# A change to a kernel

A Trainium2 kernel in Tile. Each change is traced through the code before it is run; then its result is given, and at the end why.

## The inputs

The reference program's inputs, by name, type and shape:

~~~text
x: float32 [4, 64, 64, 128]
L0_conv_cv1_w: float32 [64, 64]
L0_conv_cv1_g: float32 [64]
L0_conv_cv1_b: float32 [64]
L0_conv_in_proj_w: float32 [256, 64]
L0_conv_dw_w: float32 [3, 3, 1, 128]
L0_conv_dw_b: float32 [128]
L0_conv_x_proj_w: float32 [4, 36, 128]
L0_conv_dt_w: float32 [4, 128, 4]
L0_conv_dt_b: float32 [4, 128]
L0_conv_A_logs: float32 [512, 16]
L0_conv_Ds: float32 [512]
L0_conv_ln_g: float32 [128]
L0_conv_ln_b: float32 [128]
L0_conv_out_proj_w: float32 [64, 128]
L0_conv_cv2_w: float32 [64, 64]
L0_conv_cv2_g: float32 [64]
L0_conv_cv2_b: float32 [64]
L0_conv_bn0_g: float32 [64]
L0_conv_bn0_b: float32 [64]
L0_conv_c1_w: float32 [3, 3, 64, 64]
L0_conv_c1_b: float32 [64]
L0_conv_bn1_g: float32 [64]
L0_conv_bn1_b: float32 [64]
L0_conv_c2_w: float32 [3, 3, 64, 64]
L0_conv_c2_b: float32 [64]
L0_conv_bn2_g: float32 [64]
L0_conv_bn2_b: float32 [64]
L0_conv_c3_w: float32 [64, 64]
L0_conv_c3_b: float32 [64]
L0_conv_cv_w: float32 [64, 64]
L0_conv_cv_g: float32 [64]
L0_conv_cv_b: float32 [64]
L0_conv_cv3_w: float32 [128, 128]
L0_conv_cv3_g: float32 [128]
L0_conv_cv3_b: float32 [128]
L1_conv_ln1_w: float32 [128]
L1_conv_ln1_b: float32 [128]
L1_conv_in_proj_w: float32 [128, 512]
L1_conv_conv_w: float32 [256, 1, 3, 3]
L1_conv_conv_b: float32 [256]
L1_conv_x_proj_w: float32 [4, 40, 256]
L1_conv_dt_w: float32 [4, 256, 8]
L1_conv_dt_b: float32 [4, 256]
L1_conv_A_log: float32 [1024, 16]
L1_conv_Ds: float32 [1024]
L1_conv_onorm_w: float32 [256]
L1_conv_onorm_b: float32 [256]
L1_conv_out_proj_w: float32 [256, 128]
L1_conv_ln2_w: float32 [128]
L1_conv_ln2_b: float32 [128]
L1_conv_fc1_w: float32 [128, 512]
L1_conv_fc1_b: float32 [512]
L1_conv_fc2_w: float32 [512, 128]
L1_conv_fc2_b: float32 [128]
L2_conv_ln1_w: float32 [128]
L2_conv_ln1_b: float32 [128]
L2_conv_ln2_w: float32 [128]
L2_conv_ln2_b: float32 [128]
L2_conv_rel_pos: float32 [9, 8]
L2_conv_d_w1: float32 [392, 128]
L2_conv_d_b1: float32 [128]
L2_conv_d_w2: float32 [128, 1]
L2_conv_d_b2: float32 [1]
L2_conv_r_w1: float32 [392, 128]
L2_conv_r_b1: float32 [128]
L2_conv_r_w2: float32 [128, 1]
L2_conv_r_b2: float32 [1]
L2_conv_v_w: float32 [128, 128]
L2_conv_v_b: float32 [128]
L2_conv_o_w: float32 [128, 128]
L2_conv_o_b: float32 [128]
L2_conv_eml_gamma: float32 [1]
L2_conv_eml_lam: float32 [1]
L2_conv_eml_bias: float32 [1]
L3_conv_qkv_w: float32 [128, 384]
L3_conv_qkv_b: float32 [384]
L3_conv_proj_w: float32 [128, 128]
L3_conv_proj_b: float32 [128]
L3_conv_rpb: float32 [4, 13, 13]
L3_conv_g1_w: float32 [128, 64]
L3_conv_g1_b: float32 [64]
L3_conv_g2_w: float32 [64, 1]
L3_conv_g2_b: float32 [1]
~~~

## The kernel

This version passes the check below. Parts that the changes do not touch are left out, as marked.

~~~python
from contextlib import ExitStack
import numpy as np
import concourse.bass as bass
import concourse.tile as tile
from concourse import mybir
from concourse.masks import make_identity
F32 = mybir.dt.float32
BF16 = mybir.dt.bfloat16
AF = mybir.ActivationFunctionType
ALU = mybir.AluOpType
AX = mybir.AxisListType
PSUM = bass.MemoryType.PSUM
DRAM = bass.MemoryType.DRAM
P = 128
H = 64
HW = 64
L = HW * HW
T = 512
NCH = L // T
ROWS = T // HW
NS = 16
ND = 4
NG = 16
TS = 1024
HALVES = TS // T
NSTEP = L // TS
# ... lines 27 to 30 left out
def image(t):
    return t.rearrange("p (r w) -> p r w", w=HW)
def chunk(c):
    return slice(c * T, (c + 1) * T)
class Consts:
    def __init__(self, tc, pool, d_gather, d_spread):
        nc = tc.nc
        gather = pool.tile([P, 56], F32, name="gather")
        nc.sync.dma_start(out=gather, in_=d_gather)
        self.gather = [gather[:, 24 - 8 * jj : 56 - 8 * jj] for jj in range(4)]
        self.spread = pool.tile([96, 4, P], BF16, name="spread")
        with tc.tile_pool(name="spread32", bufs=1) as tmp:
            spread = tmp.tile([96, 4, P], F32, name="spread32")
            nc.sync.dma_start(out=spread, in_=d_spread)
            nc.vector.tensor_copy(self.spread, spread)
        self.ident = pool.tile([P, P], F32, name="ident")
        make_identity(nc, self.ident)
        self.ones128 = pool.tile([P, P], F32, name="ones128")
        nc.vector.memset(self.ones128, 1.0 / 128.0)
        self.cen128 = pool.tile([P, P], F32, name="cen128")
        nc.vector.tensor_sub(self.cen128, self.ident, self.ones128)
        self.cen256 = pool.tile([P, P], F32, name="cen256")
        self.neg256 = pool.tile([P, P], F32, name="neg256")
        nc.vector.memset(self.neg256, -1.0 / 256.0)
        nc.vector.tensor_add(self.cen256, self.ident, self.neg256)
        self.eps = pool.tile([P, 1], F32, name="eps")
        nc.vector.memset(self.eps, EPS)
class Counted:
    def __init__(self, engine, plan, kind):
        self.engine, self.plan, self.kind = engine, plan, kind
    def __getattr__(self, name):
        call = getattr(self.engine, name)
        kind = self.kind
        def counted(*args, **kw):
            out = kw.get("out", args[0] if args else None)
            if kind == "PE":
                lhs, rhs = args[1:3]
                us = (4.0e-3 if rhs.dtype == F32 else 1.0e-3) * columns(rhs) * columns(lhs) / P
            elif kind == "ACT":
                us = 1.3 if name == "preload_act_table_set" else 0.2 + 0.85e-3 * columns(out)
                if kw.get("func", args[2] if len(args) > 2 else None) in (AF.Silu, AF.Gelu):
                    us += 1.3
            else:
                us = (1.0e-3 if name.startswith("tensor_scalar") else 2.3e-3) * columns(out)
            self.plan.enter(kind, us)
            return call(*args, **kw)
# ... lines 77 to 83 stand in the diff
FOUR_LANDING = 12.0
ROWS_LANDING = 14.0
class Plan:
    def __init__(self, nc):
        self.nc = nc
# ... lines 89 to 94 stand in the diff
        self.vector, self.sync = nc.vector, nc.sync
    def enter(self, kind, us):
# ... lines 97 to 103 stand in the diff
        else:
            issue()
    def flush(self, *chains):
        posted, self.posted, held = self.posted, [], set()
        for chain, due, issue in posted:
            if chain in chains or due <= self.now and chain not in held:
                issue()
# ... lines 111 to 117 stand in the diff
        at["PE"] = max(at["PE"], self.now) + 1.1
# ... lines 119 to 130 stand in the diff
            kind = "ACT" if what == "TAB" else what
            start = max(plan.at[kind], self.ready)
            if start + USUAL[what] > plan.now + UNIT + SLACK[kind] + more:
                return False
# ... lines 135 to 145 stand in the diff
            self.next, landed = self.next
            self.ready = max(self.ready, landed)
        return True
class ScanWeights:
    def __init__(self, tc, pool, layer, d_xp, d_dtw, d_av):
        nc = tc.nc
        self.layer, self.nct, self.rank = layer, TILES[layer], RANKS[layer]
        nct, rank = self.nct, self.rank
        self.nc, self.pool, self.d_xp, self.d_dtw = nc, pool, d_xp, d_dtw
        n = ND * nct * NG
        av = pool.tile([P, n + 2 * ND * nct], F32, name=f"av{layer}")
        nc.sync.dma_start(out=av, in_=d_av)
        self.a = av[:, 0:n]
        nc.scalar.activation(self.a, self.a, AF.Exp)
        nc.vector.tensor_scalar_mul(self.a, self.a, -1.0)
        self.dtb = av[:, n : n + ND * nct].rearrange("p (k t) -> p k t", k=ND)
        ds = av[:, n + ND * nct :].rearrange("p (t k) -> p t k", t=nct)
        self.dsum = pool.tile([P, nct], F32, name=f"dsum{layer}")
        nc.vector.reduce_sum(self.dsum, ds, axis=AX.X)
    def load(self):
        nct, most = self.nct, max(TILES)
        tile = self.pool.tile([P, most * ND * (H + P)], F32, name="xpdt", tag="xpdt", bufs=1)
        self.xp = tile[:, 0 : nct * ND * H].rearrange("p (t k h) -> p t k h", t=nct, k=ND)
        at = most * ND * H
        self.dtw = tile[:, at : at + ND * nct * P].rearrange("p (k c) -> p k c", k=ND)
        self.nc.sync.dma_start(out=self.xp, in_=self.d_xp)
        for i in range(HALVES):
            self.nc.sync.dma_start(out=self.dtw[i * H : i * H + self.rank], in_=self.d_dtw)
class Task:
    def __init__(self, W, b, ct, first, xcd, yd):
        self.W, self.b, self.ct, self.xcd, self.yd = W, b, ct, xcd, yd
        self.first = first
        self.x_done = False
        self.xc, self.xdd, self.prepared, self.states, self.y = [], {}, {}, {}, None
        self.steps = [
            (k, c) for k in range(ND) for c in (reversed(range(NSTEP)) if k >= 2 else range(NSTEP))
        ]
NU = ND * NSTEP * NG
AHEAD = 22
class Scans:
    def __init__(self, tc, C, pool, psum, dram, tasks, plan):
        self.tc, self.nc, self.C, self.plan = tc, tc.nc, C, plan
        self.pool, self.psum, self.dram, self.tasks = pool, psum, dram, tasks
        self.live, self.later = {}, []
    @staticmethod
    def half(i):
        return slice(i * T, (i + 1) * T)
    @staticmethod
    def view(t, k, c, part, parts):
        n = TS // parts
        at = c * TS + part * n
        if k % 2 == 0:
            return image(t[:, at : at + n])
        return t.rearrange("p (h w) -> p w h", w=HW)[:, at // HW : (at + n) // HW, :]
# ... lines 200 to 206 stand in the diff
            return
        self.plan.flush("side")
        t.xc = [self.pool.tile([P, L], F32, name=f"xc{i}", tag=f"xc{i}", bufs=1) for i in range(t.W.nct)]
        for c in range(NSTEP):
            for i, xc in enumerate(t.xc):
                cols = slice(c * TS, (c + 1) * TS)
                self.nc.sync.dma_start(out=xc[:, cols], in_=t.xcd[i][:, cols])
                yield
    def prepare(self, t, step):
        nc, W, half, post = self.plan, t.W, self.half, self.plan.post
        begin = self.plan.now
        k, c = t.steps[step]
        R = W.rank
        rows = R + 2 * NS
        xd = self.tile("xd", 1, shape=(P, T))
        if t.first is None:
            xdd = t.xdd[step] = self.dram.tile(
                [rows, TS], F32, name="xdd", tag=f"xdd{W.layer}", bufs=(4, 2 * len(t.steps))[W.layer]
            )
            ps = self.bank()
            for ti in range(W.nct):
                for i in range(HALVES):
                    nc.tensor.matmul(
                        image(ps[i * H : (i + 1) * H, :]),
                        W.xp[:, ti, k, :],
                        self.view(t.xc[ti], k, c, i, HALVES),
                        start=ti == 0,
                        stop=ti == W.nct - 1,
                    )
                yield "PE" if ti + 1 < W.nct else "ACT"
            nc.scalar.copy(xd, ps)
            def store_xd():
                for i in range(HALVES):
                    nc.sync.dma_start(out=xdd[:, half(i)], in_=xd[i * H : i * H + rows, :])
            post("prep", store_xd)
            ready = max(self.plan.done, self.plan.now) + LANDING
            yield "PE"
        else:
            xdd, ready = t.first.xdd[step], begin
            for i in range(HALVES):
                nc.sync.dma_start(out=xd[i * H : i * H + R, :], in_=xdd[0:R, half(i)])
# ... lines 248 to 254 stand in the diff
            post("rep", lambda i=i: repeat(i), max(begin + free * UNIT, ready))
        bias = W.dtb[:, k, t.ct : t.ct + 1]
        delta, low = self.tile("delta", 1), self.tile("low", 1)
        for i in range(HALVES):
            ps = self.bank()
            nc.tensor.matmul(
                ps,
                W.dtw[i * H : i * H + R, k, t.ct * P : (t.ct + 1) * P],
                xd[i * H : i * H + R, :],
                start=True,
                stop=True,
            )
            yield "ACT"
            nc.scalar.activation(low[:, half(i)], ps, AF.Abs, bias=bias)
            nc.scalar.activation(delta[:, half(i)], ps, AF.Relu, bias=bias)
            yield "PE" if i + 1 < HALVES else "ACT"
# ... lines 271 to 276 left out
        parts = self.tile("parts", 1, shape=(P, 3, TS), dtype=BF16)
        nc.scalar.copy(parts[:, 0, :], delta)
        nc.gpsimd.tensor_mul(image(low), image(delta), self.view(t.xc[t.ct], k, c, 0, 1))
        yield "POOL"
        t.x_done = step == len(t.steps) - 1
        dud = out["du"] = self.dram.tile([P, TS], F32, name="dud", tag="dud", bufs=3)
        post("prep", lambda: nc.sync.dma_start(out=dud, in_=low))
        nc.gpsimd.tensor_sub(delta, delta, parts[:, 0, :])
        yield "ACT"
        nc.scalar.copy(parts[:, 1, :], delta)
        yield "POOL"
        nc.gpsimd.tensor_sub(parts[:, 2, :], delta, parts[:, 1, :])
        def own(part, j):
            if j == part == 0:
                out["delta"] = self.tile("dp", 2, shape=(96, 4, TS), dtype=BF16)
            nc.sync.dma_start(
                out=out["delta"][32 * part : 32 * part + 32, j, :], in_=parts[32 * j : 32 * j + 32, part, :]
            )
        for i in range(12):
            j, part = divmod(i, 3)
            post("rep", lambda part=part, j=j: own(part, j), begin + (9 + 0.7 * i) * UNIT)
        yield ""
# ... lines 299 to 305 stand in the diff
        t, step, jj, j, g = self.unit(u)
        if g == 0:
            self.plan.flush("prep")
        dud = t.prepared[step]["du"]
        dub = self.live["dub", u] = self.tile("dub", 5)
        src = bass.AP(dud.tensor, dud.offset + 8 * g * TS, [[0, NS], [TS, 8], [1, TS]])
# ... lines 312 to 318 stand in the diff
        dp = t.prepared[step]["delta"]
        da = self.live["da", u] = self.psum.tile([P, TS], F32, name="da", tag="da", bufs=2)
        for i in range(HALVES):
            cols = self.half(i)
            self.nc.tensor.matmul(da[:, cols], self.C.spread[:, jj, :], dp[:, j, cols], start=True, stop=True)
        at = (t.steps[step][0] * t.W.nct + t.ct) * NG + g
        self.nc.scalar.activation(da, da, AF.Exp, scale=t.W.a[:, at : at + 1])
# ... lines 326 to 389 stand in the diff
        first.W.load()
        for _ in self.fetch(first):
            pass
# ... lines 393 to 415 stand in the diff
                    pass
                self.plan.flush("prep", "rep")
            if rest == 0 and 0 < ahead < total // NG:
                n, step = divmod(ahead, NU // NG)
                if step == 0 and self.tasks[n].W is not self.tasks[n - 1].W:
                    self.tasks[n].W.load()
                if step == 0 and fetched < n:
# ... lines 423 to 429 stand in the diff
            next(fetch, None)
            while (pieces.count < rest - 1 or pieces.fits()) and pieces.step():
                pass
            if u >= 0:
                n, i = divmod(u, NU)
                if self.later:
                    self.later.pop(0)()
# ... lines 437 to 443 stand in the diff
class Side:
    def __init__(self, tc, C, pool, psum, dram, x_in, d0, d1, plan):
        self.tc, self.nc, self.C = tc, plan, C
        self.storing, self.free = set(), {}
        self.pool, self.psum, self.dram = pool, psum, dram
        nc = self.nc
        self.fold = self.tile("fold", shape=(P, 32))
        nc.vector.tensor_copy(self.fold, C.ident[:, 0:32])
        for i in range(1, 4):
            nc.vector.tensor_add(self.fold, self.fold, C.ident[:, 32 * i : 32 * i + 32])
        self.x0 = x_in
        nb = x_in.shape[0]
        self.x1 = dram.tile([nb, P, L], F32, name="x1")
        self.x2 = dram.tile([nb, P, L], F32, name="x2")
        self.d0a, self.d0b, d_v0 = d0
        self.v0 = self.tile("v0", tag="v0", shape=(P, d_v0.shape[1]))
        nc.sync.dma_start(out=self.v0, in_=d_v0)
        d_wa, d_wb, d_v1 = d1
        self.v1 = self.tile("v1", tag="v1", shape=(P, d_v1.shape[1]))
# ... lines 463 to 467 left out
        self.cb = self.tile("cb", shape=(P, 2))
# ... lines 469 to 478 left out
        self.bias1 = self.tile("bias1", tag="bias1", shape=(P, 8))
        self.w1a = dram.tile([P, 512], F32, name="w1a")
        self.w1b = dram.tile([P, 1280], F32, name="w1b")
        ps = self.bank()
# ... lines 483 to 488 left out
        ps = self.bank()
# ... lines 490 to 497 left out
        self.xcd, self.yd = {}, {}
        for b in range(nb):
            for layer in range(2):
                for ct in range(TILES[layer]):
                    key = layer, b, ct
                    self.xcd[key] = dram.tile([P, L], F32, name=f"xcd{layer}{b}{ct}")
                    self.yd[key] = dram.tile([P, L], F32, name=f"yd{layer}{b}{ct}")
                    self.xid[key] = dram.tile([P, L], F32, name=f"xid{layer}{b}{ct}")
                    self.szd[key] = dram.tile([P, L], F32, name=f"szd{layer}{b}{ct}")
            self.catd[b] = dram.tile([H, L], F32, name=f"catd{b}")
            self.ld[b] = [dram.tile([H, L], F32, name=f"ld{b}{i}") for i in range(2)]
    def tile(self, name, tag=None, shape=(P, T), bufs=1):
        if (tag or name) in self.storing:
# ... lines 511 to 516 stand in the diff
        if self.nc.running:
            self.free[tag] = max(self.nc.done, self.nc.now) + LANDING
        self.nc.post("side", lambda: self.nc.sync.dma_start(out=out, in_=in_))
    def flush(self):
        self.nc.flush("side")
        self.storing.clear()
    def when(self, hint, tag):
        return hint, self.free.get(tag, 0.0)
    def weights(self, src):
        self.flush()
        wt = self.tile("wts", shape=(P, 1280))[:, 0 : src.shape[1]]
        self.nc.sync.dma_start(out=wt, in_=src)
        return wt
    def act(self, out, in_, func, **kw):
        self.nc.scalar.activation(out, in_, func, **kw)
        if self.nc.running:
            self.nc.scalar.preload_act_table_set("natural_log_exp_and_others")
    def fetch(self, name, src):
        t = self.tile(name, bufs=2)
        self.nc.sync.dma_start(out=t, in_=src)
        self.landed = self.nc.now + LANDING
        return t
    @staticmethod
    def across(d, row, rows, c):
        return bass.AP(d.tensor, d.offset + row * L + c * T, [[T, P // rows], [L, rows], [1, T]])
    def tap(self, ps, lhs, pad, row, dx, **kw):
        out, at = slice(max(1 - dx, 0), min(HW + 1 - dx, HW)), slice(max(dx - 1, 0), min(HW - 1 + dx, HW))
        self.nc.tensor.matmul(image(ps)[:, :, out], lhs, pad[:, row : row + ROWS, at], **kw)
    def rows(self, pad, part, src, first, count):
        nc = self.nc
        a, b = max(first, 0), min(first + count, HW)
        if a > first:
            nc.gpsimd.memset(pad[part, 0 : a - first, :], 0.0)
        if b < first + count:
            nc.gpsimd.memset(pad[part, b - first : count, :], 0.0)
        nc.sync.dma_start(out=pad[part, a - first : b - first, :], in_=image(src)[:, a:b, :])
    def halves(self, load):
        tiles = []
        def start(n):
            pad = self.tile("pad", shape=(P, HW // 2 + 2, HW), bufs=2)
            load(pad, n)
            tiles.append((pad, self.nc.now + ROWS_LANDING))
        start(0)
        return tiles, start
    def depthwise(self, w, bias, src, dst):
# ... lines 562 to 565 left out
        nc.gpsimd.tensor_mul(
            diag,
            self.fold[0 : 3 * n].unsqueeze(1).to_broadcast([3 * n, 12, n]),
            w[0 : 3 * n].unsqueeze(2).to_broadcast([3 * n, 12, n]),
        )
        def load(pad, m):
            i, half = divmod(m, 2)
            for dy in range(3):
                self.rows(pad, slice(dy * n, (dy + 1) * n), src[i * n : (i + 1) * n], half * HW // 2 + dy - 1, HW // 2)
        tiles, start = self.halves(load)
        for m in range(8):
            i, half = divmod(m, 2)
            pad, landed = tiles.pop()
            yield "PE", landed
            ps = self.bank()
            for dx in (1, 0, 2):
                for j in range(4):
                    self.tap(
                        ps[j * n : (j + 1) * n, :], diag[:, 3 * i + dx, :], pad[0 : 3 * n], j * ROWS,
# ... lines 585 to 588 left out
                yield "PE" if dx != 2 else self.when("TAB", "o")
            o = self.tile("o")
            self.act(o, ps, AF.Silu, bias=bias[:, i : i + 1])
            self.store("o", self.across(dst, i * n, n, 4 * half), o)
    def conv(self, w, src):
        lo, hi = slice(0, H), slice(H, P)
        yield "SP"
        self.flush()
        def load(pad, half):
            self.rows(pad, hi, src, half * HW // 2 - 1, HW // 2 + 2)
            self.rows(pad, lo, src, half * HW // 2, HW // 2)
        tiles, start = self.halves(load)
        for c in range(0, NCH, 2):
            if c % 4 == 0:
                pad, landed = tiles.pop()
# ... lines 604 to 606 left out
            ps = self.bank()
            for t, (dy, dx) in enumerate(((0, 1), (0, 0), (0, 2), (2, 0), (2, 1), (2, 2))):
                part = hi if dy else slice(0, P)
                for j, half in enumerate((lo, hi)):
                    row = (c % 4 + j) * ROWS + dy
                    self.tap(ps[half, :], w[part, dx + 3 * (dy > 0), :], pad[part], row, dx, start=t == 0, stop=t == 5)
                yield "PE" if t < 5 else "ACT"
            yield c, ps
    def centered(self, xs, i):
        C, ps = self.C, self.bank()
        if len(xs) == 1:
            self.nc.tensor.matmul(ps, C.cen128, xs[0], start=True, stop=True)
        else:
            for n, x in enumerate(xs):
                self.nc.tensor.matmul(ps, C.cen256 if n == i else C.neg256, x, start=n == 0, stop=n == 1)
        return ps
    def norm(self, xs, out, then):
        nc, C = self.nc, self.C
        ds, sqs = [], []
        for i in range(len(xs)):
# ... lines 627 to 629 left out
            nc.scalar.copy(d, ps)
            ds.append(d)
            if len(xs) == 1:
                sq = self.tile("sq")
                nc.scalar.activation(sq, ps, AF.Square)
                sqs.append(sq)
# ... lines 636 to 641 left out
        ps = self.bank()
# ... lines 643 to 648 left out
        nc.scalar.activation(rs, ps, AF.Ln, bias=C.eps, scale=1.0 / len(xs))
# ... lines 650 to 786 left out
        for ct in range(2):
            yield from self.depthwise(self.dww1[:, ct, :], self.dwb1[:, ct, :], self.xid[1, b, ct], self.xcd[1, b, ct])
    def post1(self, b, chunks=range(NCH), wt=None):
# ... lines 790 to 793 left out
        def start(c):
            big = self.tile("big", shape=(P, 4, T))
            for ct in range(2):
                nc.sync.dma_start(out=big[:, ct, :], in_=self.yd[1, b, ct][:, chunk(c)])
            for ct in range(2):
                nc.sync.dma_start(out=big[:, 2 + ct, :], in_=self.szd[1, b, ct][:, chunk(c)])
# ... lines 800 to 803 left out
        for c in chunks:
            ns = []
            yield from self.norm(ys, ns, "ACT")
            x = self.fetch("x", self.x1[b, :, chunk(c)])
            for ct, n in enumerate(ns):
                nc.scalar.activation(n, n, AF.Identity, scale=self.onw[:, ct : ct + 1], bias=self.onb[:, ct : ct + 1])
                yield "POOL"
                nc.gpsimd.tensor_mul(n, n, szs[ct])
                yield "ACT" if ct == 0 else "PE"
            ps = self.bank()
            for ct, n in enumerate(ns):
                nc.tensor.matmul(ps, outp[:, ct, :], n, start=ct == 0, stop=ct == 1)
            yield "ACT"
            x2 = self.tile("x2")
            nc.scalar.copy(x2, ps)
# ... lines 819 to 825 left out
            for m in range(4):
                ps = self.bank()
# ... lines 828 to 830 left out
                yield "PE" if m < 3 else "TAB"
            self.act(hid, hid, AF.Gelu)
            yield "PE"
            ps = self.bank()
# ... lines 835 to 845 left out
class Aside(Side):
    def __init__(self, side, n, spans, bank):
        self.__dict__.update(side.__dict__)
        self.storing, self.free = set(), {}
        parts = [span[:, i * T : (i + 1) * T] for span in spans for i in range(NCH)]
        big, parts = n * NCH // 2, parts[NCH:]
        self.big = spans[0][:, big * T : (big + 4) * T].rearrange("p (i t) -> p i t", i=4)
        self.parts, self.turn, self.own_bank = dict(), 0, bank
        names = ("d0", "d1", "sq", "x2", "o", "x", "x'")
        for i, name in enumerate(names):
            self.parts[name] = parts[n * len(names) + i]
    def tile(self, name, tag=None, shape=(P, T), bufs=1):
        tag = tag or name
        if tag == "big":
            return self.big
        if bufs == 2:
            self.turn += 1
            tag += "'" * (self.turn % 2)
        return self.parts[tag]
    def bank(self):
# ... lines 866 to 868 left out
def order(nb):
    scans = [(layer, b) for layer in range(2) for b in range(nb)]
    side = [("pre0", b, None, (0, b)) for b in range(1, nb)]
    for b in range(nb):
        side += [("convs", b, None, None), ("post0", b, (0, b), None), ("pre1", b, (0, b), (1, b))]
    side += [("post1", b, (1, b), None) for b in range(nb - 1)]
    at = {which: n for n, which in enumerate(scans)}
    side = [(name, b, at.get(after, -1), at.get(before, len(scans))) for name, b, after, before in side]
    return scans, side
def scan_layers(tc, C, nb, x_in, d0, s0, d1, s1, out):
    nc = tc.nc
    with ExitStack() as es:
        pool = es.enter_context(tc.tile_pool(name="scan", bufs=1))
        side_pool = es.enter_context(tc.tile_pool(name="side", bufs=1))
        psum = es.enter_context(tc.tile_pool(name="psum", bufs=1, space=PSUM))
        dram = es.enter_context(tc.tile_pool(name="dram", bufs=1, space=DRAM))
        Ws = [ScanWeights(tc, pool, i, *d) for i, d in enumerate((s0, s1))]
        plan = Plan(nc)
        side = Side(tc, C, side_pool, psum, dram, x_in, d0, d1, plan)
        side.x2 = out
        groups, work = order(nb)
        tasks, group = [], []
        for n, (layer, b) in enumerate(groups):
            first = None
            for ct in range(TILES[layer]):
                xcd = [side.xcd[layer, b, i] for i in range(TILES[layer])]
                t = Task(Ws[layer], b, ct, first, xcd, side.yd[layer, b, ct])
                first = first or t
                tasks.append(t)
                group.append(n)
        scans = Scans(tc, C, pool, psum, dram, tasks, plan)
        last = {g: group.index(g) * NU - AHEAD - NG - 1 for g in range(1, len(groups))}
        last[len(groups)] = NU * len(tasks) - 16
        lane, current, credit = None, None, 0.0
        def between(n, i):
            nonlocal lane, current, credit
            u = n * NU + i
            done = group[n] - (1 if i >= 8 or n and group[n - 1] == group[n] else 2)
            left, rate = -(lane.count if lane else 0), 0.0
            for name, b, after, before in ([current] if lane else []) + work:
                left += PIECES[name]
                rate = max(rate, left / max(last[before] - 8 - u, 1))
            credit = min(max(credit, 0.0) + max(rate, PACE), 50.0)
            while lane or work:
                if not lane:
# ... lines 914 to 920 stand in the diff
                if not lane.step():
                    lane = None
                credit -= 1.0
        with tc.manual_schedule():
            for _ in side.pre0(0):
                pass
            nc.scalar.preload_act_table_set("natural_log_exp_and_others")
            scans.run(between)
            plan.flush("side")
            plan.running = False
            spans = [pool.tile([P, L], F32, name=name, tag=name, bufs=1) for name in ("xc0", "xc1", "y")]
# ... lines 932 to 938 stand in the diff
                lanes = [lane for lane in lanes if next(lane, None) is not None]
NB = 9
PW = HW + 2
HR = HW // 2 + 2
class Edges:
    def __init__(self, tc, C, es, nb, x_in, x_out, d_w, d_rel, d_v):
        self.nc, self.C, self.x_in, self.x_out = tc.nc, C, x_in, x_out
        nc = self.nc
        wp = es.enter_context(tc.tile_pool(name="l2w", bufs=1))
        self.pool = es.enter_context(tc.tile_pool(name="l2k", bufs=1))
        self.psum = es.enter_context(tc.tile_pool(name="l2p", bufs=1, space=PSUM))
        self.dram = es.enter_context(tc.tile_pool(name="l2d", bufs=1, space=DRAM))
        w = wp.tile([P, d_w.shape[1]], F32, name="w")
        nc.sync.dma_start(out=w, in_=d_w)
# ... lines 953 to 956 left out
        v = wp.tile([P, d_v.shape[1]], F32, name="v")
# ... lines 958 to 969 left out
        for m in range(2):
            ps = self.bank()
            nc.tensor.matmul(ps[:, 0:NB], rel[:, m * P : (m + 1) * P], rel[:, 2 * P :], start=True, stop=True)
            nc.vector.tensor_scalar_add(self.relb[:, m, :], ps[:, 0:NB], b1[:, m : m + 1])
            ps = self.bank()
            nc.tensor.matmul(ps[:, 0:1], self.wcen[:, m, :], ln1b, start=True, stop=True)
            nc.vector.tensor_scalar_add(self.relb[:, m, :], self.relb[:, m, :], ps[:, 0:1])
            ps = self.bank()
# ... lines 978 to 981 left out
        ps = self.bank()
# ... lines 983 to 992 left out
        ps = self.bank()
# ... lines 994 to 997 left out
        nc.vector.tensor_copy(fold, C.ident[:, 0:32])
        for j in range(1, 4):
            nc.vector.tensor_add(fold, fold, C.ident[:, 32 * j : 32 * j + 32])
# ... lines 1001 to 1004 left out
        for j in range(4):
            part = slice(32 * j, 32 * j + 32)
            nc.vector.tensor_copy(self.mass[part, part], row[part].to_broadcast([32, 32]))
# ... lines 1008 to 1017 left out
        for tiles in self.near:
            for t in tiles:
                nc.gpsimd.memset(t, 0.0)
        for t in self.vals:
            nc.vector.tensor_copy(t.rearrange("p h w -> p (h w)"), vb.to_broadcast([P, HR * PW]))
        self.norm = [wp.tile([P, NCH, T], F32, name=f"norm{i}") for i in range(min(nb, 2))]
        self.rstd = wp.tile([P, NCH, T], F32, name="rstd")
    def bank(self):
        return self.psum.tile([P, T], F32, name="mm", tag="mm", bufs=2)
    def tile(self, name, bufs=1, shape=(P, T)):
        return self.pool.tile(list(shape), F32, name=name, tag=name, bufs=bufs)
    def statistics(self, b, c):
        nc, C, at = self.nc, self.C, {}
        d = self.norm[b % 2][:, c, :]
        def load():
            at["x"] = self.tile("xs", 2)
            nc.sync.dma_start(out=at["x"], in_=self.x_in[b, :, chunk(c)])
        def center():
            ps = self.bank()
            nc.tensor.matmul(ps, C.cen128, at["x"], start=True, stop=True)
            nc.scalar.copy(d, ps)
        def square():
            at["sq"] = self.tile("sqs")
            nc.gpsimd.tensor_mul(at["sq"], d, d)
        def variance():
            self.variance(at["sq"], self.rstd[:, c, :])
        return [load, center, square, variance]
    def variance(self, sq, out):
        ps = self.bank()
        self.nc.tensor.matmul(ps, self.C.ones128, sq, start=True, stop=True)
        self.nc.scalar.copy(out, ps)
    def project(self, b, c):
        nc = self.nc
        n = self.norm[b % 2][:, c, :]
        s, r = divmod(c, 4)
        def scale():
            nc.gpsimd.tensor_mul(n, n, self.rstd[:, c, :])
        def part(i):
            ps = self.bank()
            nc.tensor.matmul(ps, self.wnei[:, i, :], n, start=True, stop=True)
            self.rows(self.near[i][s], 1 + r * ROWS, image(ps), i)
            if c == 4:
                self.rows(self.near[i][0], HR - 1, image(ps)[:, 0:1, :], i)
        return [scale] + [lambda i=i: part(i) for i in range(2)]
    def rows(self, pad, first, some, i):
        to = pad[:, first : first + some.shape[1], 1 : 1 + HW]
        self.nc.scalar.activation(to, some, AF.Identity, bias=self.inb[:, i : i + 1])
    def values(self, b, s):
        def part(c, rows, first):
            ps = self.bank()
            n = self.norm[b % 2][:, c, rows.start * HW : rows.stop * HW]
            ps = ps[:, 0 : n.shape[1]]
            self.nc.tensor.matmul(ps, self.vw, n, start=True, stop=True)
            self.rows(self.vals[s], first, image(ps), 2)
        pieces = [lambda r=r: part(4 * s + r, slice(0, ROWS), 1 + r * ROWS) for r in range(4)]
# ... lines 1073 to 1075 left out
        for first, second in self.near:
            self.nc.scalar.copy(second[:, 0, :], first[:, HR - 2, :])
    def edges(self, b, s, side):
        nc = self.nc
        out, steps, gone = {}, 2 * NB, 0
        def add_up(m, t, hids):
            if t == 0:
                out[m] = self.psum.tile([P, T], F32, name="out", tag=f"out{m}", bufs=1)
            for j in range(4):
                nc.tensor.matmul(
                    out[m][32 * j : 32 * j + 32, :],
                    self.w2[:, m, t, :],
                    hids[j // 2][:, j % 2, :],
                    start=t == 0,
                    stop=t == NB - 1,
                )
# ... lines 1092 to 1172 left out
    def gather(self, b, s, half, alone=False):
# ... lines 1174 to 1177 left out
        def load(t):
            gd = half["gd"]
            spread[t] = self.tile("spread", 2, (P, 4, T))
            src = bass.AP(gd.tensor, gd.offset + t * T, [[0, P], [32 * T, 4], [1, T]])
            nc.sync.dma_start(out=spread[t], in_=src)
        def gate(t, pair):
# ... lines 1184 to 1188 left out
            part = acc if t == 0 else self.tile("part", 2, (P, 2, T))
# ... lines 1190 to 1198 left out
    def outputs(self, b, s, half):
        nc, C = self.nc, self.C
        half["var"] = None
        def output(j):
            at = {}
            def load():
                at["x"] = self.tile("xo", 2)
# ... lines 1206 to 1211 left out
            def square():
                at["sq"] = self.tile("sqo")
# ... lines 1214 to 1229 left out
def staggered(chunks):
    pieces = [chunk[0] for chunk in chunks[:1]]
# ... lines 1232 to 1235 left out
def first_ahead(chunks):
    pieces = [chunk[0] for chunk in chunks[:1]]
# ... lines 1238 to 1243 left out
def layer2(tc, C, nb, x_in, x_out, d_w, d_rel, d_v):
    with ExitStack() as es:
# ... lines 1246 to 1253 left out
        with tc.manual_schedule():
# ... lines 1255 to 1258 left out
            for b in range(nb):
                for s in range(2):
# ... lines 1261 to 1269 left out
                    if halves:
                        first = [halves[-3][2]["var"]] if len(halves) > 2 else []
# ... lines 1272 to 1304 left out
def layer3(tc, C, nb, x_in, y_out, d_w, d_v, d_b, d_rpb, d_mask):
    nc = tc.nc
    NH, HD = 4, 32
    with ExitStack() as es:
        dram = es.enter_context(tc.tile_pool(name="l3d", bufs=1, space=DRAM))
        wp = es.enter_context(tc.tile_pool(name="l3w", bufs=1))
        one = es.enter_context(tc.tile_pool(name="l3a", bufs=1))
        work = es.enter_context(tc.tile_pool(name="l3k", bufs=2))
        psum = es.enter_context(tc.tile_pool(name="l3p", bufs=2, space=PSUM))
# ... lines 1314 to 1327 left out
        line = wp.tile([NH * ND2, P], F32, name="line")
# ... lines 1329 to 1334 left out
        for i, t in enumerate(CASES):
            mask = work.tile([P, NKR * HW], F32, name="mask", tag="mask")
            nc.sync.dma_start(out=mask, in_=d_mask[:, i, :])
            for h in range(NH):
                for r in range(2):
                    dist = first_key_row(t) - (2 * t + r) + KS
                    src = bass.AP(
# ... lines 1342 to 1355 left out
        for b in range(nb):
# ... lines 1357 to 1360 left out
            for c in range(NCH):
                cols = slice(c * T, (c + 1) * T)
# ... lines 1363 to 1389 left out
            for t in range(NQ):
# ... lines 1391 to 1402 left out
                total = work.tile([P, NH], F32, name="total", tag="total")
# ... lines 1404 to 1432 left out
                ps = psum.tile([P, 3, P], F32, name="ps", tag="ps", bufs=1)
# ... lines 1434 to 1446 left out
def cols(*arrays):
# ... lines 1448 to 1466 left out
def selectors():
    gather = np.zeros((P, 4, 32), np.float32)
    for p in range(P):
        for jj in range(4):
            gather[p, jj, 8 * jj + p % 8] = 1.0
    spread = np.tile(np.transpose(gather, (2, 1, 0)), (3, 1, 1))
    gather = np.concatenate([gather[:, 3, :], np.zeros((P, 24), np.float32)], 1)
# ... lines 1474 to 1545 left out
def layers(tc, nb, x_in, y_out, units, d0, s0, d1, s1, d2, d3):
    with ExitStack() as es:
        const = es.enter_context(tc.tile_pool(name="const", bufs=1))
        dram = es.enter_context(tc.tile_pool(name="between", bufs=1, space=DRAM))
        C = Consts(tc, const, *units)
# ... lines 1551 to 1566 left out
        return nc.dram_tensor(name, a.shape, mybir.dt.from_np(a.dtype), kind="ExternalInput").ap()
# ... lines 1568 to 1587 left out
~~~

## The check

Each version is built for the chip and then run in the instruction-level simulator with its race detector on. The run must end, and the outputs must be finite and agree with the reference within bounds. A version can fail by a data race, a semaphore race, a deadlock, NaN or inf, wrong values, a read of memory that it has not written, or a refusal by the build. The simulator fills memory that was never written with NaN and refuses most reads of bytes that still belong to an earlier tile. Tile gives a tile its slot at its first write; tiles of one tag take their slots in the order in which the code first writes them, while other ready work may be reordered; a deadlock over slots is found when the kernel is built.

## Change 1, to the kernel above

~~~diff
--- before.py
+++ after.py
@@ -77,7 +77,7 @@
         return counted
 def columns(t):
     return int(np.prod(t.shape[1:]))
-UNIT = 3.85
+UNIT = 3.6
 USUAL = dict(PE=2.1, ACT=0.7, TAB=3.3, POOL=1.3)
 SLACK = dict(PE=1.2, ACT=2.2, POOL=3.0)
 LANDING = 8.0
@@ -89,6 +89,7 @@
         self.at = dict(PE=0.0, ACT=0.0, POOL=0.0)
         self.now, self.done = 0.0, 0.0
         self.posted, self.running = [], False
+        self.lanes, self.holder = {}, None
         self.tensor = Counted(nc.tensor, self, "PE")
         self.scalar = Counted(nc.scalar, self, "ACT")
         self.gpsimd = Counted(nc.gpsimd, self, "POOL")
@@ -97,7 +98,7 @@
         self.done = self.at[kind] = max(self.at[kind], self.done) + us
     def start(self):
         self.at = dict(PE=0.0, ACT=0.0, POOL=0.0)
-        self.done, self.running = 0.0, True
+        self.done, self.running, self.holder = 0.0, True, None
     def post(self, chain, issue, due=0.0):
         if self.running:
             self.posted.append((chain, max(self.done, due), issue))
@@ -111,7 +112,7 @@
             else:
                 held.add(chain)
                 self.posted.append((chain, due, issue))
-    def slot(self, u, sums):
+    def slot(self, u, sums, copies):
         at = self.at
         self.now = u * UNIT
         self.flush()
@@ -119,12 +120,18 @@
         at["ACT"] = max(at["ACT"], at["PE"]) + 1.1
         at["POOL"] = max(at["POOL"], self.now - 1.2) + 2.4
         at["PE"] += sums
+        at["ACT"] += copies
 class Lane:
-    def __init__(self, plan, gen):
-        self.plan, self.gen = plan, gen
+    def __init__(self, plan, name, gen):
+        self.plan, self.name, self.gen = plan, name, gen
+        plan.lanes[name] = self
         self.next, self.ready, self.count = "", 0.0, 0
+    def blocked(self):
+        return self.next.startswith("PE") and self.plan.holder not in (None, self.name)
     def fits(self, more=0.0):
         plan = self.plan
+        if self.blocked():
+            return False
         for what in self.next.split():
             if what == "SP":
                 return self.ready <= plan.now
@@ -135,11 +142,17 @@
         return True
     def step(self):
         plan = self.plan
+        while self.blocked():
+            plan.lanes[plan.holder].step()
         plan.done = max(self.ready, plan.now)
+        reads = "ACT" in self.next or "TAB" in self.next
         try:
             self.next = next(self.gen)
         except StopIteration:
             return False
+        finally:
+            if reads and plan.holder == self.name:
+                plan.holder = None
         self.ready = plan.done
         self.count += 1
         if isinstance(self.next, tuple):
@@ -200,7 +213,8 @@
     def tile(self, name, bufs, tag=None, shape=(P, TS), dtype=F32):
         return self.pool.tile(list(shape), dtype, name=name, tag=tag or name, bufs=bufs)
     def bank(self):
-        return self.psum.tile([P, T], F32, name="mp", tag="mp", bufs=1)
+        self.plan.holder = "prep"
+        return self.psum.tile([P, T], F32, name="ms", tag="ms", bufs=1)
     def fetch(self, t):
         if t.first:
             t.xc = t.first.xc
@@ -248,7 +262,7 @@
             yield "PE", self.plan.now + LANDING
         out = t.prepared[step] = {}
         def repeat(i):
-            rep = out["BC"[i]] = self.tile("rep" + "BC"[i], 2)
+            rep = out["BC"[i]] = self.tile("rep" + "BC"[i], 2 - i)
             src = bass.AP(xdd.tensor, xdd.offset + (R + i * NS) * TS, [[TS, NS], [0, 8], [1, TS]])
             nc.sync.dma_start(out=rep, in_=src)
         for i, free in enumerate((5, 8)):
@@ -299,7 +313,8 @@
     def unit(self, u):
         n, i = divmod(u, NU)
         step, g = divmod(i, NG)
-        jj, j = divmod(g, 4)
+        i, jj, j = g // 8, g % 8 // 2, g % 2
+        j += 2 * i
         t = self.tasks[n]
         return t, step, jj, j, 4 * j + jj
     def load(self, u):
@@ -312,7 +327,9 @@
         self.nc.sync.dma_start(out=dub, in_=src)
     def times_b(self, u):
         t, step, jj, j, g = self.unit(u)
-        dbu = self.live["dbu", u] = self.tile("dbu", 3)
+        if u % 2 == 0:
+            self.live["h", u // 2] = self.tile("h", 3, shape=(P, 2, TS))
+        dbu = self.live["h", u // 2][:, u % 2, :]
         self.nc.gpsimd.tensor_mul(dbu, self.live.pop(("dub", u)), t.prepared[step]["B"])
     def decay(self, u):
         t, step, jj, j, g = self.unit(u)
@@ -326,64 +343,94 @@
     def scan(self, u):
         nc = self.nc
         t, step, jj, j, g = self.unit(u)
-        back = t.steps[step][0] >= 2
-        way = slice(None, None, -1) if back else slice(None)
-        if g == 0:
-            t.states[step] = self.tile("state", 2, shape=(P, NG))
-        da, dbu = self.live.pop(("da", u)), self.live.pop(("dbu", u))
+        way = slice(None, None, -1) if t.steps[step][0] >= 2 else slice(None)
+        da, pair = self.live.pop(("da", u)), self.live["h", u // 2]
+        h = pair[:, u % 2, :]
         nc.vector.tensor_tensor_scan(
+            h[:, way],
             da[:, way],
-            da[:, way],
-            dbu[:, way],
-            0.0 if step % NSTEP == 0 else t.states[step - 1][:, g : g + 1],
+            h[:, way],
+            0.0 if step % NSTEP == 0 else t.states[step - 1][:, u % NG : u % NG + 1],
             ALU.mult,
             ALU.add,
         )
+        if u % 2:
+            hc = self.live["hc", u // 2] = self.tile("hc", 2, shape=(P, 2, TS))
+            nc.vector.tensor_mul(hc, pair, t.prepared[step]["C"].unsqueeze(1).to_broadcast([P, 2, TS]))
+    def save(self, p):
+        t, step, jj, j, g = self.unit(2 * p)
+        pair = self.live.pop(("h", p))
+        i = 2 * p % NG
+        if i == 0:
+            t.states[step] = self.tile("state", 2, shape=(P, NG))
         if step % NSTEP < NSTEP - 1:
-            end = 0 if back else TS - 1
-            nc.vector.tensor_copy(t.states[step][:, g : g + 1], da[:, end : end + 1])
-        hc = self.live["hc", u] = self.tile("hc", 6)
-        nc.vector.tensor_mul(hc, da, t.prepared[step]["C"])
-    def sum_so_far(self, u, i):
+            end = 0 if t.steps[step][0] >= 2 else TS - 1
+            self.nc.scalar.copy(t.states[step][:, i : i + 2], pair[:, :, end])
+    def bring_c(self, u):
+        t, step, jj, j, g = self.unit(u)
+        c = self.psum.tile([P, TS], F32, name="C", tag="C", bufs=1)
+        self.nc.scalar.copy(c, t.prepared[step]["C"])
+        t.prepared[step]["C"] = c
+    @staticmethod
+    def part(t, k, c, b):
+        y = t[:, b * L // 2 : (b + 1) * L // 2]
+        if k % 2 == 0:
+            return y[:, c * T : (c + 1) * T]
+        n = TS // HW
+        return y.rearrange("p (r w) -> p w r", w=HW)[:, c * n : (c + 1) * n, :]
+    @staticmethod
+    def like_part(ps, k):
+        return ps if k % 2 == 0 else ps.rearrange("p (w r) -> p w r", r=HW // 2)
+    def sum_so_far(self, u):
         t, step, jj, j, g = self.unit(u)
         k, c = t.steps[step]
-        if i == 0:
-            self.live["yps"] = self.psum.tile([P, TS], F32, name="yps", tag="yps", bufs=1)
+        b = u % NG // 8
+        yps = self.live["yps"] = self.psum.tile([P, T], F32, name="yps", tag="yps", bufs=1)
         if k == 0:
-            if step == 0 and i == 0:
+            if step == 0 and b == 0:
                 t.skip = self.tile("skip", 1, shape=(P, P))
                 self.nc.vector.tensor_scalar_mul(t.skip, self.C.ident, t.W.dsum[:, t.ct : t.ct + 1])
-            lhs, rhs = t.skip, t.xc[t.ct]
+            for i in range(HALVES):
+                self.nc.tensor.matmul(
+                    image(yps[i * H : (i + 1) * H, :]),
+                    t.skip[:, b * H : (b + 1) * H],
+                    self.view(t.xc[t.ct], k, c, i, HALVES),
+                    start=True,
+                    stop=False,
+                )
         else:
-            lhs, rhs = self.C.ident, t.y
-        out = image(self.live["yps"][:, self.half(i)])
-        self.nc.tensor.matmul(out, lhs, self.view(rhs, k, c, i, HALVES), start=True, stop=False)
-    def add_up(self, u, i):
-        for v in range(u - 3, u + 1):
-            t, step, jj, j, g = self.unit(v)
-            cols = self.half(i)
             self.nc.tensor.matmul(
-                self.live["yps"][32 * j : 32 * j + 32, cols],
-                self.C.gather[jj],
-                self.live["hc", v][:, cols],
-                start=False,
-                stop=jj == 3,
+                self.like_part(yps, k), self.C.ident, self.part(t.y, k, c, b), start=True, stop=False
             )
-            if i == HALVES - 1:
-                del self.live["hc", v]
+    def add_up(self, p):
+        hc = self.live.pop(("hc", p))
+        for v in range(2):
+            t, step, jj, j, g = self.unit(2 * p + v)
+            for i in range(HALVES):
+                at = i * H + 32 * v
+                out = self.live["yps"][at : at + 32, :]
+                if t.steps[step][0] % 2 == 0:
+                    rhs = hc[:, v, self.half(i)]
+                else:
+                    rhs = hc[:, v, :].rearrange("p (r i l) -> p r i l", i=HALVES, l=ROWS)[:, :, i, :]
+                    out = out.rearrange("p (r l) -> p r l", l=ROWS)
+                self.nc.tensor.matmul(out, self.C.gather[jj], rhs, start=False, stop=jj == 3)
     def keep(self, u):
         nc = self.nc
         t, step, jj, j, g = self.unit(u)
-        if g != NG - 1:
+        k, c = t.steps[step]
+        b = u % NG // 8
+        if step == 0 and b == 0:
+            t.y = self.pool.tile([P, L], F32, name="y", tag="y", bufs=1)
+        nc.scalar.copy(self.part(t.y, k, c, b), self.like_part(self.live.pop("yps"), k))
+        if step < len(t.steps) - 1:
             return
-        k, c = t.steps[step]
-        if step == 0:
-            t.y = self.pool.tile([P, L], F32, name="y", tag="y", bufs=1)
-        nc.scalar.copy(self.view(t.y, k, c, 0, 1), image(self.live.pop("yps")))
-        if step == len(t.steps) - 1:
-            for c in range(NSTEP):
-                cols = slice(c * TS, (c + 1) * TS)
-                self.later.append(lambda t=t, cols=cols: nc.sync.dma_start(out=t.yd[:, cols], in_=t.y[:, cols]))
+        for i in range(HALVES):
+            for v in range(2):
+                at, to = i * H + 32 * v, b * H + 32 * v
+                src = t.y[at : at + 32, b * L // 2 : (b + 1) * L // 2].rearrange("p (a x) -> p a x", x=T)
+                dst = t.yd[to : to + 32, :].rearrange("p (a i x) -> p a i x", i=HALVES, x=T)[:, :, i, :]
+                self.later.append(lambda src=src, dst=dst: nc.sync.dma_start(out=dst, in_=src))
     def run(self, between):
         total = NU * len(self.tasks)
         first = self.tasks[0]
@@ -393,23 +440,27 @@
         for _ in self.prepare(first, 0):
             pass
         self.plan.start()
-        pieces, fetch, fetched = Lane(self.plan, iter(())), iter(()), 0
+        pieces, fetch, fetched = Lane(self.plan, "prep", iter(())), iter(()), 0
         for u in range(-7, total):
             if u >= 0:
                 self.scan(u)
-            if u >= 2:
-                self.keep(u - 2)
             if 0 <= u + 3 < total:
                 self.times_b(u + 3)
+            if u > 0 and u % 2 == 0:
+                self.add_up(u // 2 - 1)
+                self.save(u // 2 - 1)
+            if u > 0 and u % 8 == 0:
+                self.keep(u - 1)
+            if u >= 0 and u % NG == 0:
+                self.bring_c(u)
             if 0 <= u + 2 < total:
                 self.decay(u + 2)
-            if u >= 0 and u % NG in (2, 3):
-                self.sum_so_far(u, u % NG - 2)
-            if u >= 0 and u % 4 == 3:
-                self.add_up(u, 0)
-            if u > 0 and u % 4 == 0:
-                self.add_up(u - 1, 1)
-            self.plan.slot(u, (1.6 if u % 4 in (0, 3) else 0.0) + (2.1 if u % NG in (2, 3) else 0.0))
+            if u >= 0 and u % 8 == 0:
+                self.sum_so_far(u)
+            even, eighth, first_one = u % 2 == 0, u % 8 == 0, u % NG == 0
+            self.plan.slot(
+                u, 1.6 * even + 1.0 * eighth, 0.25 * even + 0.7 * eighth + 1.1 * first_one
+            )
             ahead, rest = divmod(u + AHEAD, NG)
             if rest == 0:
                 while pieces.step():
@@ -423,7 +474,7 @@
                     fetch, fetched = self.fetch(self.tasks[n]), n
                     for _ in range(self.tasks[n].W.nct):
                         next(fetch, None)
-                pieces = Lane(self.plan, self.prepare(self.tasks[n], step))
+                pieces = Lane(self.plan, "prep", self.prepare(self.tasks[n], step))
             n, step = divmod(ahead + 1, NU // NG)
             if step == 0 and fetched < n < len(self.tasks) and self.tasks[n - 1].x_done:
                 fetch, fetched = self.fetch(self.tasks[n]), n
@@ -437,7 +488,8 @@
                 between(n, i)
             if 0 <= u + 7 < total:
                 self.load(u + 7)
-        self.add_up(total - 1, 1)
+        self.add_up(total // 2 - 1)
+        self.save(total // 2 - 1)
         self.keep(total - 1)
         while self.later:
             self.later.pop(0)()
@@ -511,6 +563,7 @@
             self.flush()
         return self.pool.tile(list(shape), F32, name=name, tag=tag or name, bufs=bufs)
     def bank(self):
+        self.nc.holder = "side"
         return self.psum.tile([P, T], F32, name="ms", tag="ms", bufs=1)
     def store(self, tag, out, in_):
         self.storing.add(tag)
@@ -914,7 +967,7 @@
                     if work[0][2] > done:
                         break
                     current = work.pop(0)
-                    lane = Lane(plan, getattr(side, current[0])(current[1]))
+                    lane = Lane(plan, "side", getattr(side, current[0])(current[1]))
                 late = last[current[3]] <= u or any(last[w[3]] <= u for w in work)
                 if not late and (credit < 1.0 or not lane.fits(0.06 * credit)):
                     break
@@ -932,7 +985,10 @@
             wt = side.weights(side.w1b)
             lanes = [side] + [
                 Aside(side, n, spans, bank)
-                for n, bank in enumerate((scans.bank, lambda: psum.tile([P, TS], F32, name="da", tag="da", bufs=2)[:, 0:T]))
+                for n, bank in enumerate(
+                    lambda name=name, bufs=bufs: psum.tile([P, TS], F32, name=name, tag=name, bufs=bufs)[:, 0:T]
+                    for name, bufs in (("C", 1), ("da", 2))
+                )
             ]
             lanes = [lane.post1(nb - 1, range(n, NCH, 3), wt) for n, lane in enumerate(lanes)]
             while lanes:
~~~

### Trace

**Step 1. The hunks, in order.**
- `UNIT` goes from 3.85 to 3.6. `Plan` gains `lanes`, `holder`, and a `copies` term in `slot`.
- `Lane` gets a name, `blocked()`, a guard in `fits` and `step`, and a `finally` that clears `holder`.
- `Scans.bank` moves from PSUM tag `mp` to `ms` (bufs=1), which `Side.bank` also uses. Both set `holder`.
- `repC` goes to one buffer, `repB` stays at two.
- `unit` permutes groups. `times_b` writes half of a pair tile `h` (3 x [P,2,TS]); `dbu` goes.
- `scan` writes in place into `h`. `hc` becomes 2 x [P,2,TS] and is made once a pair. `save` copies states on ScalarE.
- `bring_c` puts C in PSUM (tag `C`, [P,TS]). `yps` becomes [P,T]; `part`, `like_part`, `sum_so_far`, `add_up` and `keep` use a folded layout of y.
- `run` reorders calls, lanes get names, and `Aside` takes banks from tags `C` and `da`.

**Step 2. PSUM and SBUF space.** Before: `mp` 1, `ms` 1, `da` 2x2, `yps` 2, total 8 banks. After: `ms` 1, `da` 4, `yps` 1, `C` 2, total 8. In SBUF, `dbu` 12 KiB becomes `h` 24, `hc` 24 becomes 16, and `repC` drops 4. The net is zero.

**Step 3. Pair slots.** At u=1 `times_b(4)` opens pair 2, with pairs 0 and 1 live. At u=3 `times_b(6)` opens pair 3 and needs pair 0. `scan(1)` made its `hc`, and `save(0)` ran at u=2. Three slots suffice. `hc(p)` is made at u=2p+1 and read by `add_up(p)` at 2p+2, so two suffice.

**Step 4. States.** `save` opens `state` at the second unit of a step and fills columns 2p%16 and the next. Step s reads `states[s-1][:, u % NG]`. The last pair of step 0 is saved at u=16 after `scan(16)`, which reads column 0 only; columns 14 and 15 are read at u=30 and 31. For `NSTEP - 1` no state is written and none is read, because the next initial value is 0.0.

**Step 5. C.** Is the single `repC` overwritten before `bring_c` reads it? Step 1 is prepared at u=-6 and `repeat(1)` is due 8 units later, u=2; `bring_c(0)` is at u=0. Step 2 begins at u=10, due u=18, after `bring_c(16)`. The PSUM copy of step 0 is last read in `scan(15)` and replaced at u=16, and pair 8 first reads the new one in `scan(17)`. The multiply has one PSUM tensor input, and so does the scan (`da`), within the limit the Trainium skill's PSUM page gives for VectorE.

**Step 6. Folded layout.** Unit g of a step gives jj=(g%8)//2, j=g%2+2(g//8). Pair member v lands on partitions `i*64+32*v`. With k odd, position in a chunk is w*64+h. The split (r i l) with l=8 gives h=16*(r%4)+8i+l. In y, part b holds row 8*(h//16)+l, and `like_part` with r=32 gives the order w*32+8*(h//16)+l. These agree. With k even, column c*512 of half i is row 16c+8i+l, the same storage. The final store to (a i x)[:, :, i, :] puts it at 1024a+512i, which is right.

**Step 7. Accumulation flags.** For k=0 two M=64 matmuls with `start=True` cover partitions 0-63 and 64-127 separately. The zero region is bank x written quadrants, so neither clears the other. For k>0 one M=128 start covers all. `add_up(3)` at u=8 comes before `keep(7)`, then `sum_so_far(8)` opens the next tile.

**Step 8. y reuse.** The four b=1 stores of a finished task are appended at the next task's u=0 and popped through u=3. The new y is first written by `keep(7)` at u=8. Closed by that order.

**Step 9. The shared `ms` bank.** One slot now serves two generators that pause between pieces. Protection is `self.next.startswith("PE") and self.plan.holder not in (None, self.name)`. Does every piece that calls `bank()` start with `next` equal to "PE..."? The second half of `prepare` does: `yield "PE"` precedes the delta matmuls, and the `t.first` branch yields "PE" too. The branch `t.first is None` does not. From the generator's start it runs `xd = self.tile(...)`, `xdd = ...`, `ps = self.bank()` and the first matmuls before any yield. A new `Lane` has `self.next = ""`, so `blocked()` is False.

**Step 10. When that start happens.** At `rest == 0` (u=10, 26, 42, ...) the old lane is drained and a new one made. Then `pieces.fits()` loops over `"".split()`, which is empty, and returns True, so `step()` runs in that slot. `bank()` sets `holder = "prep"` whatever it was. Does draining free the side's hold? It steps the side lane only while prep is at a "PE" piece; the last prep pieces are "ACT" and "POOL". So a side hold taken in slot u-1 survives.

**Step 11. Does the side hold the bank across slots?** `conv` opens `ps`, then yields "PE" after each of five taps and "ACT" after the sixth. Each tap is two matmuls of about 1.0 µs by `Counted`, in a slot of 3.6 µs that already has decay and sums on PE. `between` stops on `not lane.fits(...)` or `credit < 1.0`, so a bank is held over several slots. `depthwise` also yields "PE" twice with `ps` open. `PACE` and `PIECES` are not printed, but every non-`first` step meets this moment, sixteen per such task, so a coincidence is nearly unavoidable.

**Step 12. Following one.** Say the side has issued taps 0-2 into ms#1 at u=9. At u=10 prep issues its first matmul into ms#2, the same slot, which waits for ms#1's release. That needs taps 3-5 and the ACT read. All are issued later, and now `blocked()` makes the side wait until prep has issued its read. Under `tc.manual_schedule()` the PE stream then has the ms#2 matmul ahead of taps 3-5, which it waits for. That is a cycle. With only the ACT read outstanding, prep's `nc.scalar.copy(xd, ps)` or a later `decay` exp can precede it on ACT, which closes the same kind of cycle. The old code had `mp` apart from `ms`, so the unguarded start was harmless.

**Step 13. Remaining places.** The `finally` clears the holder after any ACT/TAB piece of its owner; in printed pieces no new bank is taken in the same resume. Left-out side lines cannot be checked. The `Aside` banks use `C` and `da` after the scans end, with matching [P, TS] shapes.

**Step 14. Weighing.** Layout, slots and flags hold up. The one fault is the unguarded first piece of `prepare`, which takes the single `ms` slot while the side's accumulation is open. The forecast is a slot deadlock found at the build, subject to the unseen pacing constants.

Verdict before the run: it deadlocks (chance of passing: 20 in 100).

### Result

The version deadlocked.

~~~text
DeadlockException: Deadlock detected!
Tile ms_2442 (needed by I-2443, InstMatmult from kernel.py::76) is waiting for a slot of tag 'ms' (without tag= or offset=, a tile's tag is its name) of pool 'psum' (bufs=1); all of that tag's slots are held by ms_2412.
Tile h_2474 (needed by I-2475, InstTensorTensor from kernel.py::333) is waiting for a slot of tag 'h' (without tag= or offset=, a tile's tag is its name) of pool 'scan' (bufs=3); all of that tag's slots are held by h_2368, h_2404, h_2450.
Tile dub_2500 (needed by I-2501, InstDMACopy from kernel.py::327) is waiting for a slot of tag 'dub' (without tag= or offset=, a tile's tag is its name) of pool 'scan' (bufs=5); all of that tag's slots are held by dub_2414, dub_2445, dub_2456, dub_2469, dub_2483.
If the tiles on a line above must be live at the same time, raise bufs= for their tag or give some of them another tag.
  line 1640, in kernel: with tile.TileContext(nc) as tc:
~~~

## Trying a fix

Steps 9 to 12 found it. `ms_2442`, needed by I-2443, is consistent with the unguarded first matmul of `prepare`; `ms_2412` is likely the side's open sum. The `h` and `dub` lines follow from the stalled queues. The `bank()` call needs a "PE" piece before it.

~~~diff
--- before.py
+++ after.py
@@ -238,4 +238,5 @@
                 [rows, TS], F32, name="xdd", tag=f"xdd{W.layer}", bufs=(4, 2 * len(t.steps))[W.layer]
             )
+            yield "PE"
             ps = self.bank()
             for ti in range(W.nct):
~~~

The resume that opens `ms` now starts from "PE", so `fits` refuses it while the side holds the bank, and a forced `step` first runs the side to its read. The space totals stay as they are. The branch gains one piece; `du` must exist before the load of the next step's first unit, when at least 14 pieces have run, which likely still suffices. The main risk is a left-out side piece that opens a bank without "PE". Chance of passing: 75 in 100.

The patched version passed the check.

The run confirms that the added `yield "PE"` cures the fault, though not which lane owned each tile; the patched version was not run on a chip. Between the two lanes it adds no more order than one shared bank needs. The first matmuls now also meet the test in `fits` for room on PE unless the step is forced, as every other "PE" piece does. A new `Lane` still starts with `self.next` empty, but no printed line opens a bank in the first piece of a side lane; `pre0`, `convs`, `post0`, the start of `pre1` and the first lines of `post1` and of `norm` are left out, so for them only the passing run speaks. That 14 pieces suffice rested partly on left-out lines.

## Why change 1 failed

With one slot, the first write of a second tile waits for the last access to the first. Where that access stands later in an engine's order, behind the waiting write or behind work that depends on it, neither can proceed. The rule follows from the code, where both `bank()` calls name tag "ms" with bufs=1, and from the message. Before the change, `mp` and `ms` were separate tags, so the two lanes could pause with sums open in any order.

On a chip. The build stops while the instructions are being ordered, so no program exists and nothing reaches a chip.

The trace in hindsight. The forecast was right, and by the real cause. Step 9 found the unguarded first piece and step 10 the slot in which it runs.

Step 4 is false in "`save` opens `state` at the second unit of a step": `save(0)` runs at u=2, the third slot. Step 11 is false in "sixteen per such task" for the first task: its step 0 is prepared before `start()` and its step 1 at u=-6, before `between` is called, so 14 remain.

Steps 11 and 12 rested on a guess, since `PACE` and `PIECES` are not printed and the effect of `manual_schedule` on order is assumed. The deadlock, and the pass of the patched version, which differs only in the added yield, bear out that the meeting happens. The space sums, 8 banks and net zero in SBUF, recount correctly.

To carry over. When generators that pause with tiles open share the slots of one tag behind a guard, check the guard's state before the first yield as well as at each yield, and look for a tile taken in that first piece.
